# Second network's value-projection bias folded into the residual stream, with setup rearranged and activation tables pre-warmed

A Trainium2 kernel in raw Bass, reviewed for correctness before it was run.

## The reference

~~~python
import numpy as np
import jax
import jax.numpy as jnp
def _softmax(x, axis=-1):
    return jax.nn.softmax(x, axis=axis)
def _gelu(x):
    return jax.nn.gelu(x, approximate=True)
def _silu(x):
    return jax.nn.silu(x)
def _sigmoid(x):
    return jax.nn.sigmoid(x)
def _layernorm(x, axis=-1, eps=1e-05):
    m = jnp.mean(x, axis=axis, keepdims=True)
    v = jnp.var(x, axis=axis, keepdims=True)
    return (x - m) / jnp.sqrt(v + eps)
def _scatter_add(tgt, idx, src, axis=0):
    return tgt.at[idx].add(src)
def _segment_sum(src, seg, n):
    return jax.ops.segment_sum(src, seg, n)
kernel_name = 'mk_adj_seq_d2_adj_r2_edc3fb'
def setup_inputs(seed: int=0):
    np.random.seed(seed)
    _w = jnp.asarray
    def _rec_inputs():
        import jax
        import jax.numpy as jnp
        _gk = jax.random.key(seed)
        x = -0.0002928 + 1 * jax.random.normal(jax.random.fold_in(_gk, 1), (64, 128, 256), jnp.float32)
        _a = jax.random.bernoulli(jax.random.fold_in(_gk, 2), 0.015625, (64, 128, 128))
        _a = jnp.logical_or(_a, jnp.swapaxes(_a, -1, -2))
        _a = jnp.logical_or(_a, jnp.eye(128, dtype=bool))
        _af = _a.astype(jnp.float32)
        adj = _af
        return (x, adj)
    x, adj = _rec_inputs()
    def _L0_gnn_setup():
        import jax, jax.numpy as jnp
        import numpy as np
        import math
        D_MODEL = 256
        NHEAD = 8
        HEAD_DIM = D_MODEL // NHEAD
        LN_EPS = 1e-05
        def _layernorm(x, g, b):
            mu = jnp.mean(x, axis=-1, keepdims=True)
            var = jnp.mean(jnp.square(x - mu), axis=-1, keepdims=True)
            return (x - mu) * jax.lax.rsqrt(var + LN_EPS) * g + b
        key = jax.random.key(seed)
        ks = jax.random.split(key, 12)
        B, N, D = (4, 1024, D_MODEL)
        s = 1.0 / math.sqrt(D)
        inp = {'hidden': jax.random.normal(ks[0], (B, N, D), jnp.float32), 'adjacency': (jax.random.uniform(ks[1], (B, N, N)) > 0.98).astype(jnp.float32), 'Wq': jax.random.normal(ks[2], (D, D), jnp.float32) * s, 'bq': jnp.zeros((D,), jnp.float32), 'Wk': jax.random.normal(ks[3], (D, D), jnp.float32) * s, 'bk': jnp.zeros((D,), jnp.float32), 'Wv': jax.random.normal(ks[4], (D, D), jnp.float32) * s, 'bv': jnp.zeros((D,), jnp.float32), 'Wo': jax.random.normal(ks[5], (D, D), jnp.float32) * s, 'bo': jnp.zeros((D,), jnp.float32), 'g1': jnp.ones((D,), jnp.float32), 'b1': jnp.zeros((D,), jnp.float32), 'g2': jnp.ones((D,), jnp.float32), 'b2': jnp.zeros((D,), jnp.float32), 'Wf1': jax.random.normal(ks[6], (D, 4 * D), jnp.float32) * s, 'bf1': jnp.zeros((4 * D,), jnp.float32), 'Wf2': jax.random.normal(ks[7], (4 * D, D), jnp.float32) * (1.0 / math.sqrt(4 * D)), 'bf2': jnp.zeros((D,), jnp.float32)}
        return inp
    _L0_gnn_all = _L0_gnn_setup()
    _L0_gnn_in = {k: v for k, v in _L0_gnn_all.items() if k in ('Wq', 'bq', 'Wk', 'bk', 'Wv', 'bv', 'Wo', 'bo', 'g1', 'b1', 'g2', 'b2', 'Wf1', 'bf1', 'Wf2', 'bf2')}
    del _L0_gnn_all
    def _L1_gnn_setup():
        import jax, jax.numpy as jnp
        import numpy as np
        EPS = 1e-06
        ALPHA = 0.2
        def layer_norm(x, g, b):
            mu = jnp.mean(x, axis=-1, keepdims=True)
            var = jnp.mean(jnp.square(x - mu), axis=-1, keepdims=True)
            return (x - mu) * jax.lax.rsqrt(var + EPS) * g + b
        def graph_attention(x, bias, W, a_src, a_dst):
            B, N, D = x.shape
            H, Dh = a_src.shape
            h = jnp.einsum('bnd,dhk->bhnk', x, W.reshape(D, H, Dh))
            s = jnp.einsum('bhnk,hk->bhn', h, a_src)
            t = jnp.einsum('bhnk,hk->bhn', h, a_dst)
            e = jax.nn.leaky_relu(s[:, :, :, None] + t[:, :, None, :], ALPHA)
            e = e + bias[:, None, :, :]
            attn = jax.nn.softmax(e, axis=-1)
            out = jnp.einsum('bhij,bhjk->bhik', attn, h)
            return out.transpose(0, 2, 1, 3).reshape(B, N, H * Dh)
        key = jax.random.key(seed)
        ks = jax.random.split(key, 8)
        B, N, D, H = (2, 1024, 256, 8)
        Dh = D // H
        sc = 1.0 / np.sqrt(D)
        return {'x': jax.random.normal(ks[0], (B, N, D), jnp.float32), 'bias': jax.random.normal(ks[1], (B, N, N), jnp.float32), 'W1': jax.random.normal(ks[2], (D, D), jnp.float32) * sc, 'a_src1': jax.random.normal(ks[3], (H, Dh), jnp.float32) * sc, 'a_dst1': jax.random.normal(ks[4], (H, Dh), jnp.float32) * sc, 'g1': jnp.ones((D,), jnp.float32), 'b1': jnp.zeros((D,), jnp.float32), 'W2': jax.random.normal(ks[5], (D, D), jnp.float32) * sc, 'a_src2': jax.random.normal(ks[6], (1, D), jnp.float32) * sc, 'a_dst2': jax.random.normal(ks[7], (1, D), jnp.float32) * sc, 'g2': jnp.ones((D,), jnp.float32), 'b2': jnp.zeros((D,), jnp.float32)}
    _L1_gnn_all = _L1_gnn_setup()
    _L1_gnn_in = {k: v for k, v in _L1_gnn_all.items() if k in ('W1', 'a_src1', 'a_dst1', 'g1', 'b1', 'W2', 'a_src2', 'a_dst2', 'g2', 'b2')}
    del _L1_gnn_all
    return {'x': x, 'adj': adj, 'L0_gnn_Wq': _L0_gnn_in['Wq'], 'L0_gnn_bq': _L0_gnn_in['bq'], 'L0_gnn_Wk': _L0_gnn_in['Wk'], 'L0_gnn_bk': _L0_gnn_in['bk'], 'L0_gnn_Wv': _L0_gnn_in['Wv'], 'L0_gnn_bv': _L0_gnn_in['bv'], 'L0_gnn_Wo': _L0_gnn_in['Wo'], 'L0_gnn_bo': _L0_gnn_in['bo'], 'L0_gnn_g1': _L0_gnn_in['g1'], 'L0_gnn_b1': _L0_gnn_in['b1'], 'L0_gnn_g2': _L0_gnn_in['g2'], 'L0_gnn_b2': _L0_gnn_in['b2'], 'L0_gnn_Wf1': _L0_gnn_in['Wf1'], 'L0_gnn_bf1': _L0_gnn_in['bf1'], 'L0_gnn_Wf2': _L0_gnn_in['Wf2'], 'L0_gnn_bf2': _L0_gnn_in['bf2'], 'L1_gnn_W1': _L1_gnn_in['W1'], 'L1_gnn_a_src1': _L1_gnn_in['a_src1'], 'L1_gnn_a_dst1': _L1_gnn_in['a_dst1'], 'L1_gnn_g1': _L1_gnn_in['g1'], 'L1_gnn_b1': _L1_gnn_in['b1'], 'L1_gnn_W2': _L1_gnn_in['W2'], 'L1_gnn_a_src2': _L1_gnn_in['a_src2'], 'L1_gnn_a_dst2': _L1_gnn_in['a_dst2'], 'L1_gnn_g2': _L1_gnn_in['g2'], 'L1_gnn_b2': _L1_gnn_in['b2']}
def reference(x, adj, L0_gnn_Wq, L0_gnn_bq, L0_gnn_Wk, L0_gnn_bk, L0_gnn_Wv, L0_gnn_bv, L0_gnn_Wo, L0_gnn_bo, L0_gnn_g1, L0_gnn_b1, L0_gnn_g2, L0_gnn_b2, L0_gnn_Wf1, L0_gnn_bf1, L0_gnn_Wf2, L0_gnn_bf2, L1_gnn_W1, L1_gnn_a_src1, L1_gnn_a_dst1, L1_gnn_g1, L1_gnn_b1, L1_gnn_W2, L1_gnn_a_src2, L1_gnn_a_dst2, L1_gnn_g2, L1_gnn_b2):
    import jax
    import jax.numpy as jnp
    def _L0_gnn_ref(hidden, adjacency, Wq, bq, Wk, bk, Wv, bv, Wo, bo, g1, b1, g2, b2, Wf1, bf1, Wf2, bf2):
        import jax, jax.numpy as jnp
        import numpy as np
        import math
        D_MODEL = 256
        NHEAD = 8
        HEAD_DIM = D_MODEL // NHEAD
        LN_EPS = 1e-05
        def _layernorm(x, g, b):
            mu = jnp.mean(x, axis=-1, keepdims=True)
            var = jnp.mean(jnp.square(x - mu), axis=-1, keepdims=True)
            return (x - mu) * jax.lax.rsqrt(var + LN_EPS) * g + b
        B, N, D = hidden.shape
        H, Hd = (NHEAD, HEAD_DIM)
        normed = _layernorm(hidden, g1, b1)
        q = (normed @ Wq + bq).reshape(B, N, H, Hd).transpose(0, 2, 1, 3)
        k = (normed @ Wk + bk).reshape(B, N, H, Hd).transpose(0, 2, 1, 3)
        v = (normed @ Wv + bv).reshape(B, N, H, Hd).transpose(0, 2, 1, 3)
        logits = jnp.einsum('bhnd,bhmd->bhnm', q, k) / math.sqrt(Hd)
        adj = adjacency[:, None, :, :]
        logits = logits + (2.0 * adj - 1.0)
        weights = jax.nn.softmax(logits, axis=-1)
        weights = weights * (0.25 + 0.75 * adj)
        weights = weights / jnp.maximum(weights.sum(axis=-1, keepdims=True), 1e-06)
        attended = jnp.einsum('bhnm,bhmd->bhnd', weights, v)
        attended = attended.transpose(0, 2, 1, 3).reshape(B, N, D)
        hidden = hidden + attended @ Wo + bo
        h2 = _layernorm(hidden, g2, b2)
        ff = jax.nn.gelu(h2 @ Wf1 + bf1, approximate=False) @ Wf2 + bf2
        return hidden + ff
    def _L1_gnn_ref(x, bias, W1, a_src1, a_dst1, g1, b1, W2, a_src2, a_dst2, g2, b2):
        import jax, jax.numpy as jnp
        import numpy as np
        EPS = 1e-06
        ALPHA = 0.2
        def layer_norm(x, g, b):
            mu = jnp.mean(x, axis=-1, keepdims=True)
            var = jnp.mean(jnp.square(x - mu), axis=-1, keepdims=True)
            return (x - mu) * jax.lax.rsqrt(var + EPS) * g + b
        def graph_attention(x, bias, W, a_src, a_dst):
            B, N, D = x.shape
            H, Dh = a_src.shape
            h = jnp.einsum('bnd,dhk->bhnk', x, W.reshape(D, H, Dh))
            s = jnp.einsum('bhnk,hk->bhn', h, a_src)
            t = jnp.einsum('bhnk,hk->bhn', h, a_dst)
            e = jax.nn.leaky_relu(s[:, :, :, None] + t[:, :, None, :], ALPHA)
            e = e + bias[:, None, :, :]
            attn = jax.nn.softmax(e, axis=-1)
            out = jnp.einsum('bhij,bhjk->bhik', attn, h)
            return out.transpose(0, 2, 1, 3).reshape(B, N, H * Dh)
        attn_in = layer_norm(x, g1, b1)
        attn = graph_attention(attn_in, bias, W1, a_src1, a_dst1) + x
        attn_in2 = layer_norm(attn, g2, b2)
        out = graph_attention(attn_in2, bias, W2, a_src2, a_dst2) + attn
        return out
    x = _L0_gnn_ref(x, adj, L0_gnn_Wq, L0_gnn_bq, L0_gnn_Wk, L0_gnn_bk, L0_gnn_Wv, L0_gnn_bv, L0_gnn_Wo, L0_gnn_bo, L0_gnn_g1, L0_gnn_b1, L0_gnn_g2, L0_gnn_b2, L0_gnn_Wf1, L0_gnn_bf1, L0_gnn_Wf2, L0_gnn_bf2)
    x = _L1_gnn_ref(x, adj, L1_gnn_W1, L1_gnn_a_src1, L1_gnn_a_dst1, L1_gnn_g1, L1_gnn_b1, L1_gnn_W2, L1_gnn_a_src2, L1_gnn_a_dst2, L1_gnn_g2, L1_gnn_b2)
    return x
_drawn_inputs = setup_inputs
def setup_inputs(seed=0):
    import zlib
    import numpy as np
    out = dict(_drawn_inputs(seed))
    spreads = {'L0_gnn_bq': (0.0, 0.304),
     'L0_gnn_bk': (0.0, 0.8),
     'L0_gnn_bv': (0.0, 0.1),
     'L0_gnn_bo': (0.0, 0.1),
     'L0_gnn_g1': (1.0, 0.2),
     'L0_gnn_b1': (0.0, 0.1),
     'L0_gnn_g2': (1.0, 0.2),
     'L0_gnn_b2': (0.0, 0.1),
     'L0_gnn_bf1': (0.0, 0.1),
     'L0_gnn_bf2': (0.0, 0.1),
     'L1_gnn_g1': (1.0, 0.2),
     'L1_gnn_b1': (0.0, 0.1),
     'L1_gnn_g2': (1.0, 0.2),
     'L1_gnn_b2': (0.0, 0.1)}
    factors = {'L1_gnn_a_src1': 5.222, 'L1_gnn_a_src2': 3.045}
    for name, (base, spread) in spreads.items():
        noise = np.random.default_rng([zlib.crc32(name.encode()), seed]).standard_normal(out[name].shape)
        drawn = base * np.exp(spread * noise) if base else spread * noise
        out[name] = jnp.asarray(drawn.astype(out[name].dtype))
    for name, factor in factors.items():
        out[name] = (out[name] * factor).astype(out[name].dtype)
    return out
~~~

## The kernel before

This version passed the check below.

Parts that the change does not touch are left out, as marked.

~~~python
from contextlib import ExitStack
import concourse.bass as bass
from concourse import mybir
F32 = mybir.dt.float32
F32R = mybir.dt.float32r
ALU = mybir.AluOpType
ACT = mybir.ActivationFunctionType
AX = mybir.AxisListType.X
P = 128
D = 256
KT = D // P
G = 4
W4 = G * P
H = 8
HD = D // H
HA = HD + 1
FF = 4 * D
FT = FF // P
LOGIT_SCALE = HD ** -0.5
LOG_3_4 = -0.2876820724517809
EXP_LIMIT = 66.0
AVW = 96
ROWS = 40
TROW = 96
def wait_for(eng, sem, value):
    if isinstance(value, int) and value <= 0:
        return
    eng.wait_ge(sem, value)
def build(nc, x, adj, wq, bq, wk, bk, wv, bv, wo, bo, g1, b1, g2, b2, wf1, bf1, wf2, bf2,
          w1, as1, ad1, lg1, lb1, w2, as2, ad2, lg2, lb2, out):
    NG = x.shape[0]
    NC = NG // G
    assert x.shape[1:] == (P, D) and NC >= 4 and NC % 2 == 0
    ctx = ExitStack()
    with ctx:
        def sb(name, shape, dt=F32):
            return ctx.enter_context(nc.sbuf_tensor(name, shape, dt))
        def sem(name):
            return ctx.enter_context(nc.semaphore(name))
        def psum(name):
            return ctx.enter_context(nc.psum_tensor(name, [P, 512], F32))
# ... lines 42 to 44 left out
        ident = sb("ident", [P, P])
        neg_half = sb("neg_half", [P, G])
        zero_g = sb("zero_g", [P, G])
        eps_l0 = sb("eps_l0", [P, G])
        eps_l1 = sb("eps_l1", [P, G])
        whl = {}
        for name, kt, n in (("wq", KT, D), ("wk", KT, D), ("wv", KT, D), ("wo", KT, D), ("wf1", KT, FF),
                            ("wf2", FT, D), ("w1", KT, D), ("w2", KT, D), ("wst1", KT, P), ("wst2", KT, P)):
            whl[name] = [sb(f"{name}_{part}", [P, kt, n], F32R) for part in ("hi", "lo")]
        ones33 = sb("ones33", [33, P], F32R)
        row_bias = {n: sb(f"row_{n}", [33, D], F32R) for n in ("c1", "c2")}
        bo_bc = sb("bo_bc", [P, D])
        bf2_bc = sb("bf2_bc", [P, D])
        cols = sb("cols", [P, 40])
        bcol = sb("bcol", [P, 14])
        sel = sb("sel", [ROWS, H, P], F32R)
        sgn = sb("sgn", [ROWS, 1])
        scl = sb("scl", [ROWS, 1])
        cb = [sb(f"cb{n}", [ROWS, 1]) for n in range(2)]
        exp_bias = sb("exp_bias", [P, 1])
        st = sb("st", [P, G, 6])
        mv = sb("mv", [P, G, 2])
# ... lines 67 to 72 left out
        REGION = 52 * 1024
# ... lines 74 to 106 left out
        e_sb = o("e_sb", [P, H, P])
        pt_sb = o("pt_sb", [P, H, P])
        att = o("att", [P, D])
        ah = o("ah", [P, D], F32R)
        al = o("al", [P, D], F32R)
        mx = o("mx", [P, H])
        nmx = o("nmx", [P, H])
        rsum = o("rsum", [P, H])
        rinv = o("rinv", [P, H])
        bv_wide = o("bv_wide", [P, KT, P])
        o = overlay(base_of_region, base_of_region + REGION)
        gh = o("gh", [P, FT, W4], F32R)
        gl = o("gl", [P, FT, W4], F32R)
        gf = [o(f"gf{r}", [P, W4]) for r in range(2)]
        o = overlay(base_of_region, base_of_region + REGION)
        gt_sb = [o(f"gt{r}", [P, G, P]) for r in range(2)]
        hb = [o(f"hb{r}", [P, G * H * HA + AVW - HA]) for r in range(2)]
        bq_sb = [o(f"bqs{r}", [P, G, 24]) for r in range(2)]
        rp = [o(f"rp{r}", [ROWS, W4], F32R) for r in range(2)]
# ... lines 126 to 134 left out
        F = [psum("F0"), psum("F1")]
        BK = ctx.enter_context(nc.psum_tensor("BK", [P, 6, 512], F32))
# ... lines 137 to 139 left out
        D_O = (3, 4, 5, 3)
# ... lines 141 to 158 left out
        adj_t = sem("adj_t")
        sp_gates = sem("sp_gates")
        kd_ld = [sem("kd_ld0"), sem("kd_ld1")]
        a_et, a_ft, a_qk, a_qkev, a_v, a_vev = (sem(n) for n in ("a_et", "a_ft", "a_qk", "a_qkev", "a_v", "a_vev"))
        a_l, a_mx, a_nm, a_e, a_tt, a_pt, a_o, a_rs, a_ri, a_att, a_at, a_ah, a_al, a_wo, a_x = (
            sem(n) for n in ("a_l", "a_mx", "a_nm", "a_e", "a_tt", "a_pt", "a_o", "a_rs", "a_ri", "a_att",
                             "a_at", "a_ah", "a_al", "a_wo", "a_x"))
        a_xb = sem("a_xb")
        b_xb = sem("b_xb")
        b_h, b_gh, b_gl, b_o, b_x = (sem(n) for n in ("b_h", "b_gh", "b_gl", "b_o", "b_x"))
        c_gt, c_st_done, c_rows, c_rb, c_bqt, c_bq, c_h, c_hb, c_one, c_zero = (
            sem(n) for n in ("c_gt", "c_st_done", "c_rows", "c_rb", "c_bqt", "c_bq", "c_h", "c_hb", "c_one", "c_zero"))
        c_rp, c_lo = sem("c_rp"), sem("c_lo")
        c_bc, c_pp, c_o, c_ev, c_rec, c_att, c_x = (sem(n) for n in ("c_bc", "c_pp", "c_o", "c_ev", "c_rec", "c_att", "c_x"))
        d_bc, d_pp, d_o, d_rec, d_y = (sem(n) for n in ("d_bc", "d_pp", "d_o", "d_rec", "d_y"))
        y_out = [sem("y_out0"), sem("y_out1")]
        CA, CB, CC, CD = 0, NC, 2 * NC, 3 * NC
        EPS = {CA: eps_l0, CB: eps_l0, CC: eps_l1, CD: eps_l1}
        def xs(i, g):
# ... lines 178 to 194 left out
        def _(dve):
# ... lines 196 to 200 left out
            def normalise(c, i, graphs=range(G)):
                dve.wait_ge(ln_rs, c + 1)
                wait_for(dve, ln_t, c * KT)
                for g in graphs:
                    dve.tensor_scalar(xn[:, g, :], xs(i, g), mv[:, g, 0:1], rstd[:, g:g + 1],
                                      ALU.subtract, ALU.mult).then_inc(ln_xn, 1)
            def ln_lo(c):
                for kt in range(KT):
                    dve.wait_ge(ln_xh, c * KT + kt + 1)
                    dve.tensor_tensor(xl[:, kt, :], F[kt][:], xh[:, kt, :].bitcast(F32), ALU.subtract).then_inc(ln_xl, 1)
            steps = [0]
            def done(ins):
                steps[0] += 1
                ins.then_inc(setup_dve, 1)
            def settle():
                dve.wait_ge(setup_dve, steps[0])
            def split(name, gain_at):
                hi, lo, w = whl[name][0], whl[name][1], stage[name]
# ... lines 219 to 226 left out
                    if gain_at is None:
                        done(dve.tensor_tensor(lo[:, kt, :], w[:, kt, :], hi[:, kt, :].bitcast(F32), ALU.subtract))
                    else:
                        done(dve.scalar_tensor_tensor(out=lo[:, kt, :], in0=w[:, kt, :], scalar=cols[:, gain_at + kt:gain_at + kt + 1],
                                                      in1=hi[:, kt, :].bitcast(F32), op0=ALU.mult, op1=ALU.subtract))
            for n in range(2):
                done(dve.memset(wst[:, n], 0.0))
                done(dve.memset(wc[:, n], 0.0))
                done(dve.memset(wa[:, n], 0.0))
            for r in row_bias.values():
                done(dve.memset(r[:].bitcast(F32), 0.0))
            done(dve.memset(ones33[:].bitcast(F32), 1.0))
            done(dve.memset(exp_bias[:], LOG_3_4 - 1.0))
            dve.wait_ge(x_in[0], 16)
            for g in range(G):
                stats(0, 0, g)
            dve.wait_ge(ln_st, G)
            aggr(0)
            setup_at["constants"] = steps[0]
            normalise(0, 0)
            dve.wait_ge(w_in[3], 16 * len(small_cols))
            dve.wait_ge(w_in[0], 64)
            split("wq", 8)
            split("wk", 8)
            split("wv", 8)
            split("wo", None)
            dve.wait_ge(setup_pe, 1)
            done(dve.tensor_tensor(bcol[:, 0:4], BK[:, 4, 0:4], cols[:, 2:6], ALU.add))
            done(dve.tensor_tensor(bv_col[:], BK[:, 4, 4:6], cols[:, 6:8], ALU.add))
            settle()
            done(dve.tensor_copy(bv_wide[:], bv_col[:].unsqueeze(2).to_broadcast([P, KT, P])))
            setup_at["projections"] = steps[0]
            def setup_rows():
                dve.wait_ge(s_ident, 6)
                done(dve.tensor_reduce(grp[:], ident[0:ROWS, :].rearrange("p (a b) -> p a b", b=8), AX, ALU.add))
                done(dve.tensor_tensor(sel[:], ident[0:ROWS, 0:H].unsqueeze(2).to_broadcast([ROWS, H, P]),
                                       ident[0:ROWS, 32:32 + H].unsqueeze(2).to_broadcast([ROWS, H, P]), ALU.add))
                settle()
                done(dve.tensor_tensor(grp[:, 8:9], grp[:, 0:1], grp[:, 4:5], ALU.add))
                done(dve.tensor_tensor(grp[:, 9:10], grp[:, 1:2], grp[:, 2:3], ALU.add))
                settle()
                done(dve.tensor_tensor(sgn[:], grp[:, 8:9], grp[:, 9:10], ALU.subtract))
                done(dve.tensor_tensor(grp[:, 10:11], grp[:, 8:9], grp[:, 2:3], ALU.subtract))
# ... lines 270 to 292 left out
                    settle()
                    done(dve.tensor_tensor(lo[:], wst[:, layer], hi[:].bitcast(F32), ALU.subtract))
                setup_at["rows"] = steps[0]
            def setup_biases():
                dve.wait_ge(setup_pe, 2)
                done(dve.tensor_tensor(bo_bc[:], BK[:, 3, 0:D], bo_bc[:], ALU.add))
                done(dve.tensor_tensor(bcol[:, 6:14], BK[:, 4, 6:14], cols[:, 14:22], ALU.add))
                for n in range(2):
                    done(dve.tensor_copy(cb[n][:], BK[0:ROWS, 4, 14 + n:15 + n]))
                settle()
                rows = (("c1", BK[0:1, 5, 0:D]), ("c2", BK[0:1, 5, D:2 * D]))
                for name, src in rows:
                    done(dve.tensor_copy(row_bias[name][0:1, :], src))
                settle()
                for name, src in rows:
                    done(dve.tensor_tensor(row_bias[name][32:33, :], src, row_bias[name][0:1, :].bitcast(F32), ALU.subtract))
                setup_at["all"] = steps[0]
            def a_ft_out(i, par):
                dve.wait_ge(a_et, i + 1)
                f = ft_sb[par][:].rearrange("p g n -> p (g n)")
                dve.scalar_tensor_tensor(out=f, in0=F[0][:], scalar=1.0 / 3.0, in1=f, op0=ALU.add, op1=ALU.mult).then_inc(a_ft, 1)
            def a_max(s):
                dve.wait_ge(a_l, s + 1)
                dve.tensor_reduce(mx[:], L_ps, AX, ALU.max).then_inc(a_mx, 1)
                dve.wait_ge(a_mx, s + 1)
                wait_for(dve, a_e, s)
                dve.tensor_scalar(nmx[:], mx[:], -LOGIT_SCALE, None, ALU.mult).then_inc(a_nm, 1)
            def a_norm(s):
                dve.wait_ge(a_o, s + 1)
                dve.tensor_scalar(rsum[:], O_ps[:, :, HD], 1e-6, None, ALU.max).then_inc(a_rs, 1)
                dve.wait_ge(a_rs, s + 1)
                dve.reciprocal(rinv[:], rsum[:]).then_inc(a_ri, 1)
                dve.wait_ge(a_ri, s + 1)
                wait_for(dve, a_at, s)
                dve.tensor_tensor(att[:].rearrange("p (h d) -> p h d", d=HD), O_ps[:, :, 0:HD],
                                  rinv[:].unsqueeze(2).to_broadcast([P, H, HD]), ALU.mult).then_inc(a_att, 1)
            def a_al_out(s):
                dve.wait_ge(a_ah, s + 1)
                dve.tensor_tensor(al[:], WO_ps, ah[:].bitcast(F32), ALU.subtract).then_inc(a_al, 1)
            def a_pt_out(s, par, g):
                dve.wait_ge(a_tt, s + 1)
                wait_for(dve, a_o, s)
                dve.tensor_tensor(pt_sb[:], ET_ps, ft_sb[par][:, g, :].unsqueeze(1).to_broadcast([P, H, P]), ALU.mult).then_inc(a_pt, 1)
            def a_resid(i, g, s):
                dve.wait_ge(a_wo, s + 1)
# ... lines 338 to 394 left out
            def b_step(i, half, par):
                final = isinstance(i, int) and i == NC - 1
                nxt = 0 if final else i + 1
                for f in range(FT):
                    if f == 2:
                        dve.wait_ge(ln_st, (i + CB + 2) * G)
                    dve.wait_ge(b_gh, i * FT + f + 1)
                    dve.tensor_tensor(gl[:, f, :], gf[f % 2][:], gh[:, f, :].bitcast(F32), ALU.subtract).then_inc(b_gl, 1)
                    if f == 0:
                        dve.wait_ge(*((b_x, G) if final else (a_x, (i + 2) * G)))
# ... lines 405 to 423 left out
            def rows_exponent(e, layer):
                dve.wait_ge(c_rows, e * 5 + 3)
                dve.scalar_tensor_tensor(out=u_sb[:].rearrange("p (g n) -> p g n", n=P),
                                         in0=F[1][0:ROWS, :].rearrange("p (g n) -> p g n", n=P), scalar=cb[layer][:, 0:1],
                                         in1=tms[:].unsqueeze(2).to_broadcast([ROWS, G, P]), op0=ALU.add, op1=ALU.add).then_inc(c_rows, 1)
                dve.wait_ge(c_rows, e * 5 + 4)
                dve.tensor_scalar(u_sb[:], u_sb[:], scl[:, 0:1], EXP_LIMIT, ALU.mult, ALU.min).then_inc(c_rows, 1)
# ... lines 431 to 520 left out
                                             scalar=bq_sb[par][:, g, 16:17], in1=gt_sb[par][:, g, :],
                                             op0=ALU.max, op1=ALU.mult).then_inc(d_pp, 1)
            def d_recip(i, g):
                dve.wait_ge(d_o, i * G + g + 1)
                dve.reciprocal(crec[:, g, 0:1], BK[:, D_O[g], D:D + 1]).then_inc(d_rec, 1)
            def d_norm(i, half, par, g):
                if g == 0:
                    wait_for(dve, y_out[par], half * 16)
                dve.wait_ge(d_rec, i * G + g + 1)
                dve.scalar_tensor_tensor(out=y_sb[par][:, g, :], in0=BK[:, D_O[g], 0:D], scalar=crec[:, g, 0:1],
                                         in1=xs(i, g), op0=ALU.mult, op1=ALU.add).then_inc(d_y, 1)
            def c2_step(i, half, par):
                back = not (isinstance(i, int) and i == 0)
                more = not (isinstance(i, int) and i == NC - 1)
                ln_lo(i + CD)
                if back:
                    d_scale(i - 1, 1 - par)
                next_stats(i, CD, range(G))
                rows_max_and_aggr(i, CD)
# ... lines 540 to 560 left out
        def _(sp):
            def gate(sem, value):
                if isinstance(value, int) and value <= 0:
                    return
                sp.wait_ge(sem, value)
                sp.sem_inc(sp_gates, 1)
            def kp(w):
                return w.rearrange("(k p) n -> p k n", p=P)
            for w, name in ((wq, "wq"), (wk, "wk"), (wv, "wv"), (wo, "wo")):
                sp.dma_start(stage[name][:], kp(w)).then_inc(w_in[0], 16)
            def load_adj(i, half, par):
                sp.dma_start(adj_in[par][:], adj[bass.ds(i * G, G)].rearrange("g p n -> p g n")).then_inc(adj_ld[par], 16)
            def load_a(i, half, par):
# ... lines 574 to 578 left out
                if isinstance(i, int) and i == 0:
                    sp.wait_ge(w_in[3], 16 * len(small_cols))
                    for w, name in ((w1, "w1"), (w2, "w2")):
                        sp.dma_start(stage[name][:], kp(w)).then_inc(w_in[2], 16)
                    for w, name in ((wf1, "wf1"), (wf2, "wf2")):
                        sp.dma_start(stage[name][:], kp(w)).then_inc(w_in[1], 16)
            def spread_k(i, par):
                gate(a_qkev, i * 4 + 4)
                for g in range(G):
                    gate(a_l, i * G + (g - 1))
                    for r in range(4):
                        rows = slice(HD * r, HD * r + HD)
                        sp.dma_start(kd_sb[g % 2][rows, :, r, :], k_sb[par][rows, :, g * P:(g + 1) * P]).then_inc(kd_ld[g % 2], 16)
            def a_step(i, half, par):
                if not (isinstance(i, int) and i == NC - 1):
# ... lines 594 to 596 left out
                if isinstance(i, int) and i == 1:
                    sp.wait_ge(setup_dve, setup_at["all"])
                    sp.wait_ge(setup_act, setup_act_steps)
                    sp.wait_ge(setup_pool, setup_pool_steps)
# ... lines 601 to 626 left out
        def _(pool):
            pool.memset(ident[:], 0.0).then_inc(s_ident, 1)
            pool.memset(neg_half[:], -0.5).then_inc(s_ident, 1)
            pool.memset(eps_l0[:], 1e-5).then_inc(s_ident, 1)
            pool.memset(eps_l1[:], 1e-6).then_inc(s_ident, 1)
            pool.memset(zero_g[:], 0.0).then_inc(s_ident, 1)
            pool.wait_ge(s_ident, 5)
            pool.affine_select(out=ident[:], in_=ident[:], compare_op=ALU.not_equal, fill=1.0, base=0,
                               pattern=[[-1, P]], channel_multiplier=1).then_inc(s_ident, 1)
            for r in range(2):
                pool.memset(v_sb[r][:], 1.0).then_inc(s_clear, 1)
                pool.memset(kd_sb[r][:], 0.0).then_inc(s_clear, 1)
            def add_bias(i, first, bias, signal):
                for g in range(G):
                    pool.wait_ge(ln_xn, (i + first) * G + g + 1)
                    pool.tensor_tensor(xs(i, g), xs(i, g), bias[:], ALU.add).then_inc(signal, 1)
            def setup_gains():
                pool.wait_ge(w_in[2], 32)
# ... lines 645 to 651 left out
            def setup_lo():
                pool.wait_ge(setup_pool, 3)
                for n, (name, gain_at) in enumerate(FF_L1):
                    hi, lo = whl[name]
                    pool.wait_ge(setup_act, n + 1)
                    pool.tensor_tensor(lo[:], (stage if gain_at is None else scaled)[name][:],
                                       hi[:].bitcast(F32), ALU.subtract).then_inc(setup_pool, 1)
            def rstd_of(c, eps):
                pool.wait_ge(ln_mv, c * G + G)
# ... lines 661 to 663 left out
            def neg_mean_of(c):
                pool.wait_ge(ln_rs, c + 1)
                pool.tensor_tensor(ve[:], mv[:, :, 0], rstd[:], ALU.mult).then_inc(ln_mr, 1)
                pool.wait_ge(ln_mr, c - CC)
                pool.tensor_tensor(neg_mr[:], zero_g[:], ve[:], ALU.subtract).then_inc(ln_nm, 1)
                pool.wait_ge(ln_nm, c - CC)
            rstd_of(0, EPS[CA])
            pool.wait_ge(w_in[3], 16 * len(small_cols))
            setup_gains()
            for first, last in ((CA, NC - 1), (CB, NC - 1), (CC, NC - 1), (CD, NC - 1)):
                def norms(i, half, par, first=first):
                    final = isinstance(i, int) and i == NC - 1
                    if first == CC and not (isinstance(i, int) and i < 2):
                        residual(i - 2)
                    if first == CB:
                        add_bias(i, CB, bf2_bc, b_xb)
                    if first == CA and not (isinstance(i, int) and i == 0):
                        add_bias(i, CA, bo_bc, a_xb)
                    if not (final and first == CD):
                        if first >= CC:
                            pool.wait_ge(ln_xn, (i + first + 1) * G)
                        rstd_of(i + first + 1, EPS[first + NC] if final else EPS[first])
                        if first >= CC:
                            neg_mean_of(i + first + 1)
                    if first == CA and isinstance(i, int) and i == 0:
                        setup_lo()
                        pool.wait_ge(setup_dve, setup_at["all"])
                        add_bias(0, CA, bo_bc, a_xb)
                    if first == CC:
                        rows_lo(i + (first - CC), par)
                def rows_lo(e, par):
                    pool.wait_ge(c_rp, e + 1)
                    pool.tensor_tensor(rp[par][32:40, :], rb[32:40, :], rp[par][32:40, :].bitcast(F32), ALU.subtract).then_inc(c_lo, 1)
                    pool.wait_ge(c_lo, e + 1)
                def residual(i):
                    for g in range(G):
                        pool.wait_ge(c_rec, i + 1)
                        wait_for(pool, c_x, i * G)
                        pool.tensor_tensor(atc[:, g, :].rearrange("p (h d) -> p h d", d=HD),
                                           o_sb[:, g, :].rearrange("p (h c) -> p h c", c=HA)[:, :, 0:HD],
                                           crec[:, g, :].unsqueeze(2).to_broadcast([P, H, HD]), ALU.mult).then_inc(c_att, 1)
                    for g in range(G):
                        pool.wait_ge(c_att, i * G + g + 1)
                        pool.tensor_tensor(xs(i, g), atc[:, g, :], xs(i, g), ALU.add).then_inc(c_x, 1)
                chunks(pool, norms)
                if first == CC:
                    residual(NC - 2)
                    residual(NC - 1)
        @block.scalar
        def _(act):
            for vec, at in small_cols:
                n = vec.shape[0] // P
                with nc.allow_non_contiguous_dma("a vector as columns"):
                    act.dma_start(cols[:, at:at + n], vec.rearrange("(k p) -> p k", p=P)).then_inc(w_in[3], 16)
            for n, a in enumerate((as1, ad1, as2, ad2)):
                act.dma_start(a_bc[n][:], a.rearrange("h k -> (h k)").partition_broadcast(P)).then_inc(w_in[4], 16)
            for dst, r in ((bo_bc, bo), (bf2_bc, bf2)):
                act.dma_start(dst[:], r.partition_broadcast(P)).then_inc(w_in[4], 16)
            def setup_hi():
                act.wait_ge(setup_pool, 3)
                act.wait_ge(w_in[1], 32)
                for name, gain_at in FF_L1:
                    act.activation(whl[name][0][:], (stage if gain_at is None else scaled)[name][:], ACT.Copy).then_inc(setup_act, 1)
            def ln_hi(c):
                for kt in range(KT):
                    act.wait_ge(ln_t, c * KT + kt + 1)
                    act.activation(xh[:, kt, :], F[kt][:], ACT.Copy).then_inc(ln_xh, 1)
            def a_adj(i, par):
                act.wait_ge(adj_t, i + 1)
                act.activation(ft_sb[par][:].rearrange("p g n -> p (g n)"), F[0][:], ACT.Exp,
                               bias=exp_bias[:, 0:1], scale=2.0).then_inc(a_et, 1)
            def a_qk_out(i, par, n):
                dst = (q_sb, k_sb)[n // 2][par][:, n % 2, :]
                act.wait_ge(a_qk, i * 4 + n + 1)
                act.activation(dst, F[(n + 1) % 2][:], ACT.Identity, bias=bcol[:, n:n + 1]).then_inc(a_qkev, 1)
            def a_v_out(i, par, n):
                act.wait_ge(a_v, i * 2 + n + 1)
# ... lines 741 to 752 left out
            def a_front_early(i, par, g):
                if g == 0:
                    ln_hi(i + CA)
                    a_adj(i, par)
                    if isinstance(i, int) and i == 0:
                        act.wait_ge(setup_dve, setup_at["projections"])
                if g == 1:
                    a_qk_out(i, par, 1)
# ... lines 761 to 777 left out
                    if not first:
                        a_exps(s)
                    if g > 0:
                        a_front_early(i, par, g)
                    if not (first or (isinstance(s, int) and s == 0)):
                        a_ah_out(s - 1)
                    a_front(i, par, g)
                if isinstance(i, int) and i == 0:
                    setup_hi()
            act.wait_ge(setup_dve, setup_at["constants"])
            act.wait_ge(s_clear, 4)
            chunks(act, a_step)
            ln_hi(CB)
            for g in range(G):
                s = (NC - 1) * G + g
                a_exps(s)
                a_ah_out(s - 1)
            a_ah_out(NG - 1)
            def b_step(i, half, par):
                for f in range(FT):
                    act.wait_ge(b_h, i * FT + f + 1)
                    if f == 0:
                        wait_for(act, b_o, i * G)
                    wait_for(act, b_gl, i * FT + (f - 1))
                    act.activation(gf[f % 2][:], BK[:, f % 4, :], ACT.Gelu, bias=bcol[:, 6 + f:7 + f])
                    act.activation(gh[:, f, :], BK[:, f % 4, :], ACT.Gelu, bias=bcol[:, 6 + f:7 + f]).then_inc(b_gh, 1)
                ln_hi(i + CB + 1)
            act.wait_ge(a_x, NG)
            chunks(act, b_step)
            def normalise(i, first, graphs):
                if isinstance(i, int) and i == NC - 1:
                    if first == CD:
                        return
                    nxt = 0
                else:
                    nxt = i + 1
                c = i + first + 1
                act.wait_ge(ln_nm, c - CC)
                act.wait_ge(ln_t, c * KT)
                for g in graphs:
                    act.activation(xn[:, g, :], xs(nxt, g), ACT.Identity, scale=rstd[:, g:g + 1],
                                   bias=neg_mr[:, g:g + 1]).then_inc(ln_xn, 1)
            def c_front(i, par, first):
                c = i + first
# ... lines 822 to 825 left out
                act.wait_ge(adj_t, c - NC + 1)
                act.activation(gt_sb[par][:].rearrange("p g n -> p (g n)"), F[0][:], ACT.Exp).then_inc(c_gt, 1)
                if first == CC:
                    act.wait_ge(c_rows, i * 5 + 5)
                    wait_for(act, c_lo, i)
                    act.activation(rb[0:ROWS, :], u_sb[:], ACT.Exp).then_inc(c_rb, 1)
                    act.activation(rp[par][:], u_sb[:], ACT.Exp).then_inc(c_rp, 1)
                    normalise(i, CC, range(G))
                else:
# ... lines 835 to 837 left out
                    else:
                        act.wait_ge(d_bc, i)
                    act.activation(rb[0:ROWS, :], u_sb[:], ACT.Exp).then_inc(c_rb, 1)
                    normalise(i, CD, (0, 1, 2))
            def d_hb(i, par, n):
# ... lines 843 to 869 left out
        def _(pe):
            def three(dst, w_hi, w_lo, m_hi, m_lo, start, stop):
                pe.matmul(dst, w_hi, m_hi, start=start, stop=False)
                pe.matmul(dst, w_hi, m_lo, start=False, stop=False)
                return pe.matmul(dst, w_lo, m_hi, start=False, stop=stop)
            def wide(dst, name, at):
                hi, lo = whl[name]
                for kt in range(KT):
                    r = three(dst, hi[:, kt, at:at + P], lo[:, kt, at:at + P], xh[:, kt, :], xl[:, kt, :], kt == 0, kt == KT - 1)
                return r
            def tall(dst, name, g, bias, start):
                hi, lo = whl[name]
                if bias is not None:
                    pe.matmul(dst, ones33[:], row_bias[bias][:], start=start, stop=False, skip_group_check=True)
                for kt in range(KT):
                    n = slice(g * P, (g + 1) * P)
                    pe.matmul(dst, xh[:, kt, n], hi[:, kt, :], start=start and bias is None and kt == 0, stop=False, skip_group_check=True)
                    pe.matmul(dst, xl[:, kt, n], hi[:, kt, :], start=False, stop=False, skip_group_check=True)
                    r = pe.matmul(dst, xh[:, kt, n], lo[:, kt, :], start=False, stop=(kt == KT - 1), skip_group_check=True)
                return r
            def ln_turn(c):
                pe.wait_ge(ln_xn, c * G + G)
                for kt in range(KT):
                    for g in range(G):
                        r = pe.transpose(F[kt][:, g * P:(g + 1) * P], xn[:, g, kt * P:(kt + 1) * P], ident[:])
                    r.then_inc(ln_t, 1)
            def bias_column(w, m, width, b_at, rows, col):
                for kt in range(KT):
                    r = pe.matmul(BK[0:rows, 4, col:col + 1], w[:, kt, m:m + width], cols[:, b_at + kt:b_at + kt + 1],
# ... lines 899 to 905 left out
            r.then_inc(setup_pe, 1)
            def setup_biases():
                pe.wait_ge(w_in[1], 32)
                pe.wait_ge(w_in[2], 32)
                for m in range(FT):
                    bias_column(stage["wf1"], m * P, P, 12, P, 6 + m)
                pe.wait_ge(setup_dve, setup_at["rows"])
                for layer, b_at in ((0, 22), (1, 26)):
                    bias_column(wc[:, layer], 0, ROWS, b_at, ROWS, 14 + layer)
                for kt in range(KT):
                    pe.matmul(BK[:, 3, 0:D], bv_wide[:, kt, :], stage["wo"][:, kt, :], start=(kt == 0), stop=(kt == KT - 1))
                for dst, name, vec, at in ((BK[0:1, 5, 0:D], "w1", cols, 22), (BK[0:1, 5, D:2 * D], "w2", cols, 26)):
                    for kt in range(KT):
                        r = pe.matmul(dst, vec[:, at + kt:at + kt + 1], stage[name][:, kt, :],
                                      start=(kt == 0), stop=(kt == KT - 1), skip_group_check=True)
                r.then_inc(setup_pe, 1)
                pe.wait_ge(setup_dve, setup_at["all"])
            pe.wait_ge(s_ident, 6)
            def a_proj(i, n):
                wait_for(pe, *(((ln_xl, (i + CA) * KT + 2)), (a_ft, i + 1), (a_qkev, i * 4 + 1), (a_qkev, i * 4 + 2))[n])
                wide(F[(n + 1) % 2][:], ("wq", "wk")[n // 2], (n % 2) * P).then_inc(a_qk, 1)
            def a_vproj(i, g):
                n, e = g // 2, g % 2
                pe.wait_ge(a_qkev, i * 4 + 3 + n)
                r = tall(F[1 - n][:, e * D:(e + 1) * D], "wv", g, None, e == 0)
                if e == 1:
                    r.then_inc(a_v, 1)
            def adj_turn(c, half, par, first):
                before = {CA: 0, CC: NC // 2, CD: NC}[first]
                pe.wait_ge(adj_ld[par], (half + 1 + before) * 16)
                pe.wait_ge(ln_xl, c * KT + 1)
                for g in range(G):
                    r = pe.transpose(F[0][:, g * P:(g + 1) * P], adj_in[par][:, g, :], ident[:])
                r.then_inc(adj_t, 1)
# ... lines 940 to 988 left out
            def a_step(i, half, par):
                first = isinstance(i, int) and i == 0
                for g in range(G):
# ... lines 992 to 1001 left out
                        adj_turn(i + CA, half, par, CA)
                    if g == 0 and first:
                        pe.wait_ge(setup_dve, setup_at["projections"])
                    if prev:
                        a_av(s - 1, *((i - 2, par, G - 1) if g == 0 else (i - 1, 1 - par, g - 1)))
                    a_front_a(i, g)
                    if prev:
                        a_attn_turn(s - 1)
                    a_front_b(i, g)
                    if not first:
                        a_turn(s)
                if first:
                    setup_biases()
            chunks(pe, a_step)
            pe.wait_ge(a_vev, 2 * NC)
            ln_turn(CB)
            for g in range(G):
                s = (NC - 1) * G + g
                a_logits(s, NC - 1, (NC - 1) % 2, g)
# ... lines 1021 to 1069 left out
            def c1_front(i, half, par, h):
# ... lines 1071 to 1075 left out
                if h == 2:
                    c_st(i, CC, 1)
                if h == 3:
                    pe.wait_ge(c_gt, i + 1)
                if h == 5:
                    c_b_turn(i, CC)
                if h == 6:
                    pe.wait_ge(c_bq, i + 1)
                for g in {3: (0,), 4: (1,), 6: (2, 3)}.get(h, ()):
                    r = tall(F[g // 2][:, (g % 2) * D:(g % 2 + 1) * D], "w1", g, "c1", g % 2 == 0)
                    if g % 2 == 1:
                        r.then_inc(c_h, 1)
            def c_bcast(i, par, h):
                pe.wait_ge(c_rp, i + 1)
                pe.wait_ge(c_lo, i + 1)
                wait_for(pe, c_pp, i * H + (h - 1))
                pe.matmul(BK[:, h % 2, :], sel[:, h, :], rp[par][:], start=True, stop=True).then_inc(c_bc, 1)
            def c_av(i, par, h):
                pe.wait_ge(c_pp, i * H + h + 1)
# ... lines 1095 to 1119 left out
            def d_bcast(i):
                pe.wait_ge(c_rb, i + NC + 1)
                wait_for(pe, d_pp, i * G)
                pe.matmul(BK[:, 0, :], sel[0:32, 0, :].bitcast(F32), rb[0:32, :], start=True, stop=True).then_inc(d_bc, 1)
            def d_av(i, par, g):
                if g == 0:
                    pe.wait_ge(c_hb, (i + NC) * 2 + 2)
                    pe.wait_ge(c_one, i + NC + 1)
                pe.wait_ge(d_pp, i * G + g + 1)
                if g == 3:
                    pe.wait_ge(d_y, i * G + 1)
                else:
                    wait_for(pe, d_y, i * G + (g - G + 1 if g else 0))
                pe.matmul(BK[:, D_O[g], 0:D + 1], pp[0][:, g, :], hb[par][:, g * (D + 1):(g + 1) * (D + 1)],
                          start=True, stop=True).then_inc(d_o, 1)
            def d_h(i, g):
                r = tall(BK[:, 1 + g // 2, (g % 2) * D:(g % 2 + 1) * D], "w2", g, "c2", g % 2 == 0)
                if g % 2 == 1:
                    r.then_inc(c_h, 1)
            def c2_step(i, half, par):
                back = not (isinstance(i, int) and i == 0)
                c_turn(i, CD)
                if back:
                    d_bcast(i - 1)
                adj_turn(i + CD, half, par, CD)
                for kt in range(KT):
# ... lines 1146 to 1161 left out
_INS = ['x', 'adj', 'L0_gnn_Wq', 'L0_gnn_bq', 'L0_gnn_Wk', 'L0_gnn_bk', 'L0_gnn_Wv', 'L0_gnn_bv', 'L0_gnn_Wo', 'L0_gnn_bo',
# ... lines 1163 to 1165 left out
def kernel(**inputs):
# ... lines 1167 to 1172 left out
    for name in _INS:
        a = _np.ascontiguousarray(inputs[name])
        arrays[f"in_{name}_dram"] = a
        args.append(nc.dram_tensor(f"in_{name}_dram", a.shape, _mybir.dt.from_np(a.dtype), kind="ExternalInput").ap())
    args.append(nc.dram_tensor("out_0_dram", inputs["x"].shape, _mybir.dt.float32, kind="ExternalOutput").ap())
# ... lines 1178 to 1181 left out
~~~

## The change

The layer-norm shift pushed through W1 and W2 gives a constant row on every node, and attention weights sum to one. The change therefore drops that row from the projection matmuls and has GpSimd add it to the residual instead, as the first network's `bo` and `bf2` already are. This removes one ones-row matmul per graph and layer, together with the `ones33` and `row_bias` tiles. The broadcast biases come straight from wide matmuls, TensorE waits for the last setup step later, and dummy activations load the Exp and Gelu tables ahead of their use.

~~~diff
--- before.py
+++ after.py
@@ -50,12 +50,10 @@
         whl = {}
         for name, kt, n in (("wq", KT, D), ("wk", KT, D), ("wv", KT, D), ("wo", KT, D), ("wf1", KT, FF),
                             ("wf2", FT, D), ("w1", KT, D), ("w2", KT, D), ("wst1", KT, P), ("wst2", KT, P)):
             whl[name] = [sb(f"{name}_{part}", [P, kt, n], F32R) for part in ("hi", "lo")]
-        ones33 = sb("ones33", [33, P], F32R)
-        row_bias = {n: sb(f"row_{n}", [33, D], F32R) for n in ("c1", "c2")}
-        bo_bc = sb("bo_bc", [P, D])
-        bf2_bc = sb("bf2_bc", [P, D])
+        bo_bc, bf2_bc, c1_bc, c2_bc = (sb(n, [P, D]) for n in ("bo_bc", "bf2_bc", "c1_bc", "c2_bc"))
+        warm = sb("warm", [P, G])
         cols = sb("cols", [P, 40])
         bcol = sb("bcol", [P, 14])
         sel = sb("sel", [ROWS, H, P], F32R)
         sgn = sb("sgn", [ROWS, 1])
@@ -112,9 +110,9 @@
         mx = o("mx", [P, H])
         nmx = o("nmx", [P, H])
         rsum = o("rsum", [P, H])
         rinv = o("rinv", [P, H])
-        bv_wide = o("bv_wide", [P, KT, P])
+        b_wide = [o(f"b_wide{n}", [P, KT, P]) for n in range(3)]
         o = overlay(base_of_region, base_of_region + REGION)
         gh = o("gh", [P, FT, W4], F32R)
         gl = o("gl", [P, FT, W4], F32R)
         gf = [o(f"gf{r}", [P, W4]) for r in range(2)]
@@ -164,8 +162,9 @@
             sem(n) for n in ("a_l", "a_mx", "a_nm", "a_e", "a_tt", "a_pt", "a_o", "a_rs", "a_ri", "a_att",
                              "a_at", "a_ah", "a_al", "a_wo", "a_x"))
         a_xb = sem("a_xb")
         b_xb = sem("b_xb")
+        c_xb, d_xb = sem("c_xb"), sem("d_xb")
         b_h, b_gh, b_gl, b_o, b_x = (sem(n) for n in ("b_h", "b_gh", "b_gl", "b_o", "b_x"))
         c_gt, c_st_done, c_rows, c_rb, c_bqt, c_bq, c_h, c_hb, c_one, c_zero = (
             sem(n) for n in ("c_gt", "c_st_done", "c_rows", "c_rb", "c_bqt", "c_bq", "c_h", "c_hb", "c_one", "c_zero"))
         c_rp, c_lo = sem("c_rp"), sem("c_lo")
@@ -232,11 +231,8 @@
             for n in range(2):
                 done(dve.memset(wst[:, n], 0.0))
                 done(dve.memset(wc[:, n], 0.0))
                 done(dve.memset(wa[:, n], 0.0))
-            for r in row_bias.values():
-                done(dve.memset(r[:].bitcast(F32), 0.0))
-            done(dve.memset(ones33[:].bitcast(F32), 1.0))
             done(dve.memset(exp_bias[:], LOG_3_4 - 1.0))
             dve.wait_ge(x_in[0], 16)
             for g in range(G):
                 stats(0, 0, g)
@@ -252,12 +248,12 @@
             split("wo", None)
             dve.wait_ge(setup_pe, 1)
             done(dve.tensor_tensor(bcol[:, 0:4], BK[:, 4, 0:4], cols[:, 2:6], ALU.add))
             done(dve.tensor_tensor(bv_col[:], BK[:, 4, 4:6], cols[:, 6:8], ALU.add))
-            settle()
-            done(dve.tensor_copy(bv_wide[:], bv_col[:].unsqueeze(2).to_broadcast([P, KT, P])))
             setup_at["projections"] = steps[0]
             def setup_rows():
+                for n, b in enumerate((bv_col[:], cols[:, 22:24], cols[:, 26:28])):
+                    done(dve.tensor_copy(b_wide[n][:], b.unsqueeze(2).to_broadcast([P, KT, P])))
                 dve.wait_ge(s_ident, 6)
                 done(dve.tensor_reduce(grp[:], ident[0:ROWS, :].rearrange("p (a b) -> p a b", b=8), AX, ALU.add))
                 done(dve.tensor_tensor(sel[:], ident[0:ROWS, 0:H].unsqueeze(2).to_broadcast([ROWS, H, P]),
                                        ident[0:ROWS, 32:32 + H].unsqueeze(2).to_broadcast([ROWS, H, P]), ALU.add))
@@ -298,15 +294,10 @@
                 done(dve.tensor_tensor(bo_bc[:], BK[:, 3, 0:D], bo_bc[:], ALU.add))
                 done(dve.tensor_tensor(bcol[:, 6:14], BK[:, 4, 6:14], cols[:, 14:22], ALU.add))
                 for n in range(2):
                     done(dve.tensor_copy(cb[n][:], BK[0:ROWS, 4, 14 + n:15 + n]))
-                settle()
-                rows = (("c1", BK[0:1, 5, 0:D]), ("c2", BK[0:1, 5, D:2 * D]))
-                for name, src in rows:
-                    done(dve.tensor_copy(row_bias[name][0:1, :], src))
-                settle()
-                for name, src in rows:
-                    done(dve.tensor_tensor(row_bias[name][32:33, :], src, row_bias[name][0:1, :].bitcast(F32), ALU.subtract))
+                done(dve.tensor_copy(c1_bc[:], BK[:, 5, 0:D]))
+                done(dve.tensor_copy(c2_bc[:], BK[:, 5, D:2 * D]))
                 setup_at["all"] = steps[0]
             def a_ft_out(i, par):
                 dve.wait_ge(a_et, i + 1)
                 f = ft_sb[par][:].rearrange("p g n -> p (g n)")
@@ -526,8 +517,9 @@
             def d_norm(i, half, par, g):
                 if g == 0:
                     wait_for(dve, y_out[par], half * 16)
                 dve.wait_ge(d_rec, i * G + g + 1)
+                dve.wait_ge(d_xb, i * G + g + 1)
                 dve.scalar_tensor_tensor(out=y_sb[par][:, g, :], in0=BK[:, D_O[g], 0:D], scalar=crec[:, g, 0:1],
                                          in1=xs(i, g), op0=ALU.mult, op1=ALU.add).then_inc(d_y, 1)
             def c2_step(i, half, par):
                 back = not (isinstance(i, int) and i == 0)
@@ -676,8 +668,12 @@
                     if first == CC and not (isinstance(i, int) and i < 2):
                         residual(i - 2)
                     if first == CB:
                         add_bias(i, CB, bf2_bc, b_xb)
+                    if first == CC:
+                        add_bias(i, CC, c1_bc, c_xb)
+                    if first == CD:
+                        add_bias(i, CD, c2_bc, d_xb)
                     if first == CA and not (isinstance(i, int) and i == 0):
                         add_bias(i, CA, bo_bc, a_xb)
                     if not (final and first == CD):
                         if first >= CC:
@@ -702,8 +698,9 @@
                         pool.tensor_tensor(atc[:, g, :].rearrange("p (h d) -> p h d", d=HD),
                                            o_sb[:, g, :].rearrange("p (h c) -> p h c", c=HA)[:, :, 0:HD],
                                            crec[:, g, :].unsqueeze(2).to_broadcast([P, H, HD]), ALU.mult).then_inc(c_att, 1)
                     for g in range(G):
+                        pool.wait_ge(c_xb, i * G + g + 1)
                         pool.wait_ge(c_att, i * G + g + 1)
                         pool.tensor_tensor(xs(i, g), atc[:, g, :], xs(i, g), ALU.add).then_inc(c_x, 1)
                 chunks(pool, norms)
                 if first == CC:
@@ -783,8 +780,10 @@
                         a_ah_out(s - 1)
                     a_front(i, par, g)
                 if isinstance(i, int) and i == 0:
                     setup_hi()
+            act.wait_ge(s_ident, 6)
+            act.activation(warm[:], zero_g[:], ACT.Exp)
             act.wait_ge(setup_dve, setup_at["constants"])
             act.wait_ge(s_clear, 4)
             chunks(act, a_step)
             ln_hi(CB)
@@ -801,10 +800,12 @@
                     wait_for(act, b_gl, i * FT + (f - 1))
                     act.activation(gf[f % 2][:], BK[:, f % 4, :], ACT.Gelu, bias=bcol[:, 6 + f:7 + f])
                     act.activation(gh[:, f, :], BK[:, f % 4, :], ACT.Gelu, bias=bcol[:, 6 + f:7 + f]).then_inc(b_gh, 1)
                 ln_hi(i + CB + 1)
+            act.activation(warm[:], zero_g[:], ACT.Gelu)
             act.wait_ge(a_x, NG)
             chunks(act, b_step)
+            act.activation(warm[:], zero_g[:], ACT.Exp)
             def normalise(i, first, graphs):
                 if isinstance(i, int) and i == NC - 1:
                     if first == CD:
                         return
@@ -876,15 +877,13 @@
                 hi, lo = whl[name]
                 for kt in range(KT):
                     r = three(dst, hi[:, kt, at:at + P], lo[:, kt, at:at + P], xh[:, kt, :], xl[:, kt, :], kt == 0, kt == KT - 1)
                 return r
-            def tall(dst, name, g, bias, start):
+            def tall(dst, name, g, start):
                 hi, lo = whl[name]
-                if bias is not None:
-                    pe.matmul(dst, ones33[:], row_bias[bias][:], start=start, stop=False, skip_group_check=True)
                 for kt in range(KT):
                     n = slice(g * P, (g + 1) * P)
-                    pe.matmul(dst, xh[:, kt, n], hi[:, kt, :], start=start and bias is None and kt == 0, stop=False, skip_group_check=True)
+                    pe.matmul(dst, xh[:, kt, n], hi[:, kt, :], start=start and kt == 0, stop=False, skip_group_check=True)
                     pe.matmul(dst, xl[:, kt, n], hi[:, kt, :], start=False, stop=False, skip_group_check=True)
                     r = pe.matmul(dst, xh[:, kt, n], lo[:, kt, :], start=False, stop=(kt == KT - 1), skip_group_check=True)
                 return r
             def ln_turn(c):
@@ -911,24 +910,21 @@
                     bias_column(stage["wf1"], m * P, P, 12, P, 6 + m)
                 pe.wait_ge(setup_dve, setup_at["rows"])
                 for layer, b_at in ((0, 22), (1, 26)):
                     bias_column(wc[:, layer], 0, ROWS, b_at, ROWS, 14 + layer)
-                for kt in range(KT):
-                    pe.matmul(BK[:, 3, 0:D], bv_wide[:, kt, :], stage["wo"][:, kt, :], start=(kt == 0), stop=(kt == KT - 1))
-                for dst, name, vec, at in ((BK[0:1, 5, 0:D], "w1", cols, 22), (BK[0:1, 5, D:2 * D], "w2", cols, 26)):
+                for n, (dst, name) in enumerate(((BK[:, 3, 0:D], "wo"), (BK[:, 5, 0:D], "w1"), (BK[:, 5, D:2 * D], "w2"))):
                     for kt in range(KT):
-                        r = pe.matmul(dst, vec[:, at + kt:at + kt + 1], stage[name][:, kt, :],
+                        r = pe.matmul(dst, b_wide[n][:, kt, :], stage[name][:, kt, :],
                                       start=(kt == 0), stop=(kt == KT - 1), skip_group_check=True)
                 r.then_inc(setup_pe, 1)
-                pe.wait_ge(setup_dve, setup_at["all"])
             pe.wait_ge(s_ident, 6)
             def a_proj(i, n):
                 wait_for(pe, *(((ln_xl, (i + CA) * KT + 2)), (a_ft, i + 1), (a_qkev, i * 4 + 1), (a_qkev, i * 4 + 2))[n])
                 wide(F[(n + 1) % 2][:], ("wq", "wk")[n // 2], (n % 2) * P).then_inc(a_qk, 1)
             def a_vproj(i, g):
                 n, e = g // 2, g % 2
                 pe.wait_ge(a_qkev, i * 4 + 3 + n)
-                r = tall(F[1 - n][:, e * D:(e + 1) * D], "wv", g, None, e == 0)
+                r = tall(F[1 - n][:, e * D:(e + 1) * D], "wv", g, e == 0)
                 if e == 1:
                     r.then_inc(a_v, 1)
             def adj_turn(c, half, par, first):
                 before = {CA: 0, CC: NC // 2, CD: NC}[first]
@@ -1007,8 +1003,10 @@
                     a_front_a(i, g)
                     if prev:
                         a_attn_turn(s - 1)
                     a_front_b(i, g)
+                    if isinstance(i, int) and i == 1 and g == 0:
+                        pe.wait_ge(setup_dve, setup_at["all"])
                     if not first:
                         a_turn(s)
                 if first:
                     setup_biases()
@@ -1081,9 +1079,9 @@
                     c_b_turn(i, CC)
                 if h == 6:
                     pe.wait_ge(c_bq, i + 1)
                 for g in {3: (0,), 4: (1,), 6: (2, 3)}.get(h, ()):
-                    r = tall(F[g // 2][:, (g % 2) * D:(g % 2 + 1) * D], "w1", g, "c1", g % 2 == 0)
+                    r = tall(F[g // 2][:, (g % 2) * D:(g % 2 + 1) * D], "w1", g, g % 2 == 0)
                     if g % 2 == 1:
                         r.then_inc(c_h, 1)
             def c_bcast(i, par, h):
                 pe.wait_ge(c_rp, i + 1)
@@ -1132,9 +1130,9 @@
                     wait_for(pe, d_y, i * G + (g - G + 1 if g else 0))
                 pe.matmul(BK[:, D_O[g], 0:D + 1], pp[0][:, g, :], hb[par][:, g * (D + 1):(g + 1) * (D + 1)],
                           start=True, stop=True).then_inc(d_o, 1)
             def d_h(i, g):
-                r = tall(BK[:, 1 + g // 2, (g % 2) * D:(g % 2 + 1) * D], "w2", g, "c2", g % 2 == 0)
+                r = tall(BK[:, 1 + g // 2, (g % 2) * D:(g % 2 + 1) * D], "w2", g, g % 2 == 0)
                 if g % 2 == 1:
                     r.then_inc(c_h, 1)
             def c2_step(i, half, par):
                 back = not (isinstance(i, int) and i == 0)
~~~

## The check

The check is the build for the chip, then a run in the instruction-level simulator with its race detector on. The run must end, and the outputs must be finite and agree with the reference within bounds. The ways it can end:

A. it passes
B. a data race: two accesses to the same memory (SBUF, PSUM or DRAM) that nothing orders, a PSUM bank conflict among them
C. a semaphore race: a wait that different increments can meet, or an increment or clear that is not ordered with a wait and can change what the wait sees
D. deadlock or hang: instructions wait on each other for ever, whether the build finds the cycle, the simulator stops, or the run times out
E. NaN or inf turns up in an output or on the way
F. wrong values: finite, but they differ from the reference by more than the check allows
G. a read of memory that was never written or still holds another tile's data, or an access out of bounds
H. the build refuses the kernel: no space, an operand or instruction that the hardware rules do not allow, or a check of the builder such as low-precision accumulation
I. the chip stops the program with an error

## The review, before the run

**Algebra.** With h = xnW + c, softmax(e)·h = softmax(e)·xnW + c, because numerator and denominator share the same weights. The scores keep their own bias through `cb`. `c1_bc` is in (h d) order, like `atc`. It is added before the layer-2 statistics, which matches `attn = ... + x`. Safe.

**Bias production.** `b_wide[n]` repeats column b over 128 outputs, so every PSUM row is b@W. Columns 22:24 and 26:28 are those the old code used, and `stage` is unscaled. Bank 5 takes two groups one after the other. The second start clears bits, not the finished first half. Safe.

**`tall` without the bias matmul.** The even graph starts the bank. The odd graph writes the other half with start=False onto cleared bits. This is what `wv` already did. Safe.

**Setup order.** The `settle()` between writing `bv_col` and copying it is gone, and the copy moved into `setup_rows`. If that runs after `a_ft_out(0)`, the chain `a_et` → `adj_t` → `ln_xl` passes through a later VectorE instruction and orders it. The call site is not shown, so a small risk remains. PE reads `b_wide` after `setup_at["rows"]`.

**Moved PE wait.** VectorE reads banks 3, 4 and 5 in `setup_biases`. PE now waits for "all" before `a_turn(0)`. This is safe if the logits occupy banks 0 and 1, and the placement suggests that. Moving the wait later adds no cycle.

**Space.** Removed: 512 + 2·1024 bytes per partition. Added: 2·1024 + 16. The phase-A overlay grows by 2 KiB inside 52 KiB. The visible tiles plus a guess at the hidden ones come to about 51 KiB.

**Warm-up.** `zero_g` is ready at `s_ident` 6. `warm` is never read, and its three writes are separated by waits that depend on later ScalarE work. Safe.

**`c_xb`, `d_xb` counts.** Each gets G per trip. `residual(i)` runs two trips after `add_bias(i)` and waits for `i * G + g + 1`. `d_norm` waits likewise. The producing GpSimd trip comes first, and no cycle was found.

**`ln_xn` against `add_bias`: least trusted.** `add_bias` waits per graph: `pool.wait_ge(ln_xn, (i + first) * G + g + 1)`. That means "graph g is normalised" only if the four increments of a chunk arrive in graph order.

In phases A and B VectorE supplies them. In phase CC, ScalarE does `normalise(i, CC, range(G))`. Chunk 0 of CD also comes from ScalarE alone.

For later CD chunks ScalarE does only `normalise(i, CD, (0, 1, 2))`, so graph 3 is done elsewhere. VectorE's `normalise` takes a `graphs` argument, and its `c2_step` defines `more`, which would guard such a call on the last trip. Graph 3 is therefore probably VectorE's.

Before the change every visible wait on `ln_xn` in this phase was a full multiple of G (`ln_turn`, and GpSimd's wait before `rstd_of`). For those, the order of the two engines did not matter. Now, for chunk i = 1 with NC = 16, the base is (1+48)·4 = 196.

GpSimd waits for 197 and then writes `xs(1, 0)`. VectorE's graph 3 can supply 197 while ScalarE is still in its `rb` Exp and has not read `xs(1, 0)`. Waits 198 and 199 are equally ambiguous; only 200 implies all four.

Nothing visible orders the two engines' normalisations: VectorE needs `ln_rs` and `ln_t`, ScalarE needs `ln_nm` and `ln_t`. The preceding GpSimd wait covers the previous chunk, not this one. A detector would report the ambiguous wait, or else the unordered read and write of `xs`. If graph 3 instead runs later on ScalarE, the counts are sound and the version should pass.

**Numerics.** The bias is now an fp32 sum instead of a split row. Safe.

Chances: A 0.32, B 0.20, C 0.36, D 0.03, E 0.01, F 0.02, G 0.01, H 0.04, I 0.01.

Forecast: C

## The result

The version failed with a semaphore race.

~~~text
SemaphoreRace: Pool (I-4041) waits for semaphore $119 ln_xn >= 197, which can be met by DVE (I-2288) (incremented it to 197) and also by Activation (I-5305) (incremented it to 198): on hardware the wait may pass after either.
~~~

## The repair

A later version passed the same check. Against the failing version:

~~~diff
--- before.py
+++ after.py
@@ -624,19 +624,19 @@
             pool.memset(zero_g[:], 0.0).then_inc(s_ident, 1)
             pool.wait_ge(s_ident, 5)
             pool.affine_select(out=ident[:], in_=ident[:], compare_op=ALU.not_equal, fill=1.0, base=0,
                                pattern=[[-1, P]], channel_multiplier=1).then_inc(s_ident, 1)
             for r in range(2):
                 pool.memset(v_sb[r][:], 1.0).then_inc(s_clear, 1)
                 pool.memset(kd_sb[r][:], 0.0).then_inc(s_clear, 1)
             def add_bias(i, first, bias, signal):
                 for g in range(G):
-                    pool.wait_ge(ln_xn, (i + first) * G + g + 1)
+                    pool.wait_ge(ln_xn, (i + first) * G + G)
                     pool.tensor_tensor(xs(i, g), xs(i, g), bias[:], ALU.add).then_inc(signal, 1)
             def setup_gains():
                 pool.wait_ge(w_in[2], 32)
                 pool.wait_ge(w_in[1], 32)
                 for name, gain_at in FF_L1:
                     if gain_at is not None:
                         w = stage[name]
                         pool.tensor_tensor(scaled[name][:], w[:],
                                            cols[:, gain_at:gain_at + KT].unsqueeze(2).to_broadcast([P, KT, w.shape[2]]),
~~~

## Why

**The fault.** `add_bias` waits once per graph with `pool.wait_ge(ln_xn, (i + first) * G + g + 1)`. The count means "graph g is normalised" only if the four increments of a chunk arrive in graph order. The change did not touch that line. It gave it a new caller, `add_bias(i, CD, c2_bc, d_xb)`, in a phase where two engines raise `ln_xn`.

**The number in the message.** With 64 graphs, NC = 16 and `CD = 3 * NC` = 48. Setting (i + first) · 4 + g + 1 = 197 gives i + first = 49 and g = 0. Only `first == CD` with i = 1 gives this, since i stops at 15. The other visible GpSimd wait on `ln_xn` uses multiples of G, so 197 points to `add_bias`, the line that the repair changed.

**Who raises it.** ScalarE's `normalise(i, CD, (0, 1, 2))` in trip i = 0 serves chunk c = 0 + 48 + 1 = 49. It leaves graph 3 out. The tool names DVE as the engine that raised the count to 197. Its call is in omitted lines, but VectorE's visible `normalise` increments `ln_xn`, and graph 3 is the one left over.

**The order of events.**
- In the previous CD trip GpSimd runs `pool.wait_ge(ln_xn, (i + first + 1) * G)`, a wait for 196, and only then `rstd_of(49)`. Increments 197 to 200 are therefore the four graphs of chunk 49.
- VectorE gates its part on `ln_rs` and `ln_t`. ScalarE gates its part on `ln_nm` and `ln_t`, after its `rb` Exp. No visible line orders the two.
- In the run reported, VectorE supplied 197 and ScalarE 198. ScalarE's first increment in the chunk is graph 0, so the count of 197 could release GpSimd to write `xs(1, 0)` before ScalarE had signalled its read of it.

**The repair.** The one changed line waits for `(i + first) * G + G`, which is 200 here. All four increments are needed, so the order of the engines no longer matters. Increments of chunk 50 cannot stand in for them: they need `rstd_of(50)`, which GpSimd issues after this `add_bias`. Every read of the chunk by a normalisation thus precedes the write. This is a cure, not a silenced check.

The line is shared, so it also makes the CA, CB and CC calls wait for whole chunks. The CA and CB calls passed with the per-graph count before the change. Limiting the wider wait to CD would be narrower (not run).

**Unrelated lines.** The table warm-up, the `b_wide` tiles, the bias broadcasts, the moved TensorE wait and the removal of the bias matmul remain in the version that passed.

**Not settled.** The evidence does not show VectorE's call itself, whether the output of the failing version would have left its bounds, or whether the wait for graphs 1 and 2 would have been reported next.

## On a chip

It could do harm on a chip when VectorE finishes first: GpSimd could add `c2_bc` to `xs(1, 0)` before or while ScalarE normalises it, so the projection input could carry a bias that the statistics never saw. This rests on the code and the tool's "on hardware the wait may pass after either", and on the Trainium skill's architecture overview, which says the engines run in parallel and unsynchronised access to the same memory is a real hazard. No chip run is shown.

## The review in hindsight

The review named the right letter and the right place. The deciding step was to ask what `add_bias`'s per-graph count assumes, and then to look for each engine that raises `ln_xn` in each phase. `normalise(i, CD, (0, 1, 2))` showed three graphs where four are counted, and VectorE's `graphs` argument suggested where the fourth went.

It then worked out base 196 for chunk i = 1 with NC = 16 and said that VectorE could supply 197 ahead of ScalarE. The tool's report agrees: the wait for 197, DVE at 197 and Activation at 198. It also noted that the earlier visible waits in this phase were multiples of G, which fits the version before having passed.

The forecast was held with little confidence, 0.36 against 0.32 for a pass, because VectorE's call is left out. That was fair, and the review said what would make the counts sound instead. No real flaw stands out.

## What to carry to other kernels

When a helper that waits on a partial count gets a new caller, list every engine that increments that semaphore in the new phase. A count inside a group identifies a member only if one engine raises it in a fixed order, or something orders the engines. If the work is split between engines, consider a wait for the whole group or a semaphore for each engine. Then check which reads each wait covers, and that the next group cannot start raising the count early.
